# A change to a kernel

A Trainium2 kernel in raw Bass. Each change is traced through the code before it is run; then its result is given, and at the end why.

## The inputs

From the reference program:

~~~python
kernel_name = 'mk_conv_preact_d2_conv_nchw256_4965d5'
~~~

The reference program's inputs, by name, type and shape:

~~~text
x: float32 [8, 256, 56, 56]
L0_conv_dw_off_w: float32 [256, 1, 7, 7]
L0_conv_dw_off_b: float32 [256]
L0_conv_pw_off_w: float32 [18, 256, 1, 1]
L0_conv_pw_off_b: float32 [18]
L0_conv_dw_msk_w: float32 [256, 1, 7, 7]
L0_conv_dw_msk_b: float32 [256]
L0_conv_pw_msk_w: float32 [9, 256, 1, 1]
L0_conv_pw_msk_b: float32 [9]
L0_conv_weight: float32 [256, 256, 3, 3]
L0_conv_bias: float32 [256]
L1_conv_conv_w: float32 [256, 1024]
L1_conv_gamma: float32 [256]
L1_conv_beta: float32 [256]
~~~

## The kernel

This version passes the check below. Parts that the changes do not touch are left out, as marked.

~~~python
from contextlib import ExitStack
# ... lines 2 to 7 stand in the diff
ACT = mybir.ActivationFunctionType
B, C, H, W = 8, 256, 56, 56
P = 128
CH = C // P
HW = H * W
ROWS = 8
NG = H // ROWS
GP = ROWS * W
TROWS = 2
NT = ROWS // TROWS
TP = TROWS * W
K = 9
# ... lines 20 to 31 stand in the diff
SPLIT = 5 * NT
UH = H // 2
# ... lines 34 to 48 stand in the diff
    with ExitStack() as ctx:
        def sb(name, shape, dt=F32):
            return ctx.enter_context(nc.sbuf_tensor(name, shape, dt))
# ... lines 52 to 58 stand in the diff
        bias_s = sb("bias_s", [P, CH])
        gamma_s = sb("gamma_s", [P, CH])
        beta_s = sb("beta_s", [P, CH])
        ident = sb("ident", [P, P])
        sel = sb("sel", [P, NO])
# ... lines 64 to 72 stand in the diff
        clamped = sb("clamped", [TP, NT, 2 * K])
        cell_i = sb("cell_i", [TP, NT, 2 * K], I32)
# ... lines 75 to 87 left out
        slots_all = sb("slots", [P, SLOTS, 4, C])
        slots = slots_all[0:TP]
        comb = sb("comb", [TP, SBUFS, C])
# ... lines 91 to 99 stand in the diff
        ybuf = sb("ybuf", [P, 2, GP])
        st_y = sb("st_y", [P, CH, B * NG, 6])
        bn = sb("bn", [P, CH, 8])
        banks = [ctx.enter_context(nc.psum_tensor(f"bank{i}", [P, 512], F32)) for i in range(8)]
# ... lines 104 to 118 stand in the diff
        z_ready = sem("z_ready")
        z_copied = sem("z_copied")
        off_ready = sem("off_ready")
        front_dve = sem("front_dve")
        idx_ready = sem("idx_ready")
        idx_staged = sem("idx_staged")
        slot_claimed = sem("slot_claimed")
        sp_passed, dve_passed, pe_passed = sem("sp_passed"), sem("dve_passed"), sem("pe_passed")
# ... lines 127 to 131 left out
        combined = sem("combined")
        comb_read = sem("comb_read")
        samp_ready = sem("samp_ready")
        samp_copied = sem("samp_copied")
# ... lines 136 to 142 stand in the diff
        x1_normed = sem("x1_normed")
        x1_extended = sem("x1_extended")
        y_mm = sem("y_mm")
        y_chain = sem("y_chain")
        y_ready = sem("y_ready")
        rows_free = sem("rows_free")
        ybuf_free = sem("ybuf_free")
# ... lines 150 to 167 stand in the diff
            return n // NT, n % NT
# ... lines 169 to 186 stand in the diff
            last_front()
            second_image(B - 2)
# ... lines 189 to 196 left out
        def _(sp):
# ... lines 198 to 213 left out
            ):
                sp.dma_start(dst, src).then_inc(loaded, 16)
# ... lines 216 to 238 stand in the diff
                        sp.sem_inc(sp_passed, 1)
# ... lines 240 to 257 stand in the diff
                    sp.dma_start(x1_v[bass.ds(bb, 1), :, :, bass.ds(j * GP, GP)]
# ... lines 259 to 301 stand in the diff
                    return
                g = bb * NG + j
                ring = g % RING
                pool.wait_ge(idx_ready, g + 1 + PRIMED)
                def stage_indices(buf, n_staged):
                    nc.gpsimd.tensor_copy(buf[:].rearrange("p t k -> p (t k)"),
                                          idx_ring[:, bass.ds(ring, 1), :].rearrange("p a n -> p (a n)"))\
# ... lines 309 to 315 stand in the diff
                        stage_indices(idx_b, 2)
                    buf = idx_a if n < SPLIT else idx_b
                    pool.wait_ge(combined, after_combined(g, n - SLOTS))
                    pool.sem_inc(slot_claimed, 1)
                    pool.indirect_dma_start(
                        slots[:, n % SLOTS, :, :].rearrange("p s c -> p (s c)"), None,
                        tables[bp].rearrange("e s c -> e (s c)"),
                        bass.IndirectOffsetOnAxis(ap=buf[:, t, k:k + 1], axis=0),
                    ).then_inc(gathered[n % SLOTS], 16)
# ... lines 325 to 339 stand in the diff
            dve.sem_inc(combined, SLOTS)
            dve.wait_ge(setup_dve, 1)
            dve.wait_ge(loaded, N_LOADS * 16)
            for c in range(CH):
                for kx in range(KS):
                    for f, lo, hi in ((0, 0, 2 * K), (1, 2 * K, NO)):
                        n = hi - lo
                        taps = dw_tmp[:, f, c, :].rearrange("p (y x) -> p y x", x=KS)[:, :, kx:kx + 1]
# ... lines 348 to 355 stand in the diff
                                                   dwb_s[:, f, c:c + 1], None, ALU.add)
            last.then_inc(setup_dve, 1)
            src = [l1_tmp[:, i * CH * C:(i + 1) * CH * C].rearrange("p (m o) -> p m o", m=CH) for i in range(3)]
            sums = l1_tmp[:, 3 * CH * C:5 * CH * C].rearrange("p (a m o) -> p a m o", a=2, m=CH)
            scale = 0.5 / 16
# ... lines 361 to 368 left out
            for i, s in ((1, scale), (2, scale), (3, scale), (4, -scale)):
                last = nc.vector.tensor_scalar(w_l1[:, :, i, :], w_l1[:, :, i, :], s, None, ALU.mult)
            last.then_inc(setup_dve, 1)
            dve.wait_ge(setup_pe, 1)
            nc.vector.tensor_tensor(bias_row, off_ps[0:TP, 0:NO], pwb_tmp, ALU.add).then_inc(setup_dve, 1)
            dve.wait_ge(setup_dve, 6)
# ... lines 375 to 380 stand in the diff
                dve.sem_inc(dve_passed, 1)
                nc.vector.bn_aggr(q[:, 0:2], stats).then_inc(s["dve"], 1)
                dve.wait_ge(s["dve"], n * 5 + 1)
                nc.vector.scalar_tensor_tensor(q[:, 1:2], q[:, 0:1], q[:, 0:1], q[:, 1:2],
                                               ALU.mult, ALU.add).then_inc(s["dve"], 1)
                dve.wait_ge(s["pe"], n + 1)
                nc.vector.tensor_copy(q[:, 2:4], stat_ps[kind]).then_inc(s["dve"], 1)
                dve.wait_ge(s["dve"], n * 5 + 3)
                nc.vector.scalar_tensor_tensor(q[:, 6:7], q[:, 2:3], q[:, 2:3], q[:, 3:4],
                                               ALU.mult, ALU.subtract).then_inc(s["dve"], 1)
                dve.wait_ge(s["std"], n + 1)
                nc.vector.reciprocal(q[:, 4:5], q[:, 7:8]).then_inc(s["dve"], 1)
# ... lines 393 to 410 stand in the diff
                def after(i):
                    dve.wait_ge(front_dve, first + i)
                dve.wait_ge(off_ready, f + 1 + PRIMED)
                nc.vector.tensor_tensor(pos[:], off_ps[0:TP, 0:NT * NO].rearrange("p (t o) -> p t o", o=NO),
                                        base[:, bass.ds(j * NT, NT), :], ALU.add).then_inc(front_dve, 1)
# ... lines 416 to 427 left out
                nc.vector.tensor_tensor(frac[:], clamped[:], cell[:], ALU.subtract).then_inc(front_dve, 1)
                nc.vector.scalar_tensor_tensor(row_f[:], cell[:, :, 0:K], float(TS), cell[:, :, K:2 * K],
                                               ALU.mult, ALU.add).then_inc(front_dve, 1)
                after(8)
                nc.vector.tensor_scalar(frac0[:], frac[:], -1.0, 1.0, ALU.mult, ALU.add).then_inc(front_dve, 1)
# ... lines 433 to 439 stand in the diff
                nc.vector.tensor_tensor(my[:, 0], frac0[:, :, 0:K], pos[:, :, 2 * K:NO], ALU.mult)\
                    .then_inc(front_dve, 1)
                after(11)
                for cy in range(2):
                    for cx in range(2):
                        dst = wt_ring[:, bass.ds(ring, 1), 2 * cy + cx, :].rearrange("p a (t k) -> p (a t) k", t=NT)
                        last = nc.vector.tensor_tensor(dst, my[:, cy], (frac if cx else frac0)[:, :, K:2 * K],
# ... lines 447 to 468 left out
            def last_front():
                indices_and_weights(B * NG - 1, NG - 1)
            def step(fb, bb, lb, j, fp, bp, last=False):
# ... lines 472 to 477 stand in the diff
                            second_layer(lb, j, m)
                    return
# ... lines 480 to 485 stand in the diff
                        second_layer(lb, j, Y_AT.index(k - 1))
                if not last:
                    first_tap(g + 1)
                dve.wait_ge(tap_done, g * K + K + PRIMED)
                dve.wait_ge(xres_loaded, g * 16 + 16)
# ... lines 491 to 498 left out
            def second_layer(lb, j, m):
                done = lb * (CH * NG * 3) + j * (CH * 3) + 3 * m
# ... lines 501 to 503 left out
                for odd in range(2):
                    ins = nc.vector.scalar_tensor_tensor(
# ... lines 506 to 540 left out
            for m in range(CH):
                dve.wait_ge(bn_std, 4 * CH)
                nc.vector.tensor_tensor(bn[:, m, 5:6], bn[:, m, 0:1], bn[:, m, 4:5], ALU.mult).then_inc(bn_std, 1)
            for m in range(CH):
                dve.wait_ge(bn_std, 5 * CH)
# ... lines 546 to 556 stand in the diff
            def std(kind, n):
                s, q = norm[kind], nrm[kind]
# ... lines 559 to 574 stand in the diff
                    act.wait_ge(gathered[n % SLOTS], g * (GATHERS // SLOTS * 16) + 16 * (n // SLOTS + 1))
                    act.wait_ge(comb_read, g * GATHERS + (n + 1))
                    nc.scalar.mul(comb[:, n % SBUFS, :], slots[:, n % SLOTS, 0, :], wts0[:, t, k:k + 1])\
                        .then_inc(product, 1)
            def first_tap(g):
# ... lines 580 to 585 left out
                act.wait_ge(wts0_staged, g + 1)
# ... lines 587 to 604 stand in the diff
                    for i in range(ZS):
                        part = slice(32 * i, 32 * i + 32)
# ... lines 607 to 609 left out
                def copy_u():
                    act.wait_ge(u_ready, lb * (NG + 1) + (j + 2))
                    half_rows(bass.ds(j * UR + (1 + UR), UR))
                if lb is not None:
# ... lines 614 to 629 stand in the diff
                            act.wait_ge(samp_ready, g * K + (k + 1))
                        else:
                            act.wait_ge(comb_read, g * GATHERS + (SBUFS + NT * (k + 1)))
                        act.wait_ge(tap_done, g * K + k + PRIMED)
                        nc.scalar.copy(samp[:, c, :], samp_ps[c][:, 0:GP]).then_inc(samp_copied, 1)
                for k in range(K):
                    if k + 1 < K:
# ... lines 637 to 649 stand in the diff
                    nc.scalar.activation(x1img[:, m, cols], x1img[:, m, cols], ACT.Identity,
                                         bias=nrm[f"m{m}"][:, 5:6], scale=nrm[f"m{m}"][:, 4:5])\
                        .then_inc(x1_normed, 1)
# ... lines 653 to 657 left out
            def second_image(b):
# ... lines 659 to 668 left out
                act.wait_ge(y_ready, b * (CH * NG) + PRIMED)
                act.wait_ge(u_ready, b * (NG + 1) + 1)
# ... lines 671 to 677 stand in the diff
            act.wait_ge(bn_std, CH)
            for m in range(CH):
                nc.scalar.activation(bn[:, m, 2:3], bn[:, m, 1:2], ACT.Sqrt, bias=eps_s[:, 0:1], scale=1.0)\
# ... lines 681 to 690 stand in the diff
            pe.wait_ge(loaded, N_LOADS * 16)
            pe.wait_ge(setup_dve, 2)
            for f, lo, hi in ((0, 0, 2 * K), (1, 2 * K, NO)):
                for c in range(CH):
                    last = nc.tensor.matmul(off_ps[0:TP, lo:hi], dwb_wide[:, f, c, :], pw_s[:, c, lo:hi],
# ... lines 696 to 698 left out
            for primed in (rows_turned, off_ready, z_ready, tap_done):
                pe.sem_inc(primed, PRIMED)
            pe.wait_ge(setup_dve, SETUP_DVE)
            def stat(kind, n):
                s = norm[kind]
# ... lines 704 to 736 stand in the diff
                    for t in range(NT):
                        ins = nc.tensor.matmul(off_ps[0:TP, t * NO:(t + 1) * NO],
                                               z_s[:, t * TP:(t + 1) * TP], sel[:], start=True, stop=True)
                    ins.then_inc(off_ready, 1)
# ... lines 741 to 750 stand in the diff
                    if m == 0:
                        pe.wait_ge(y_ready, lb * (CH * NG) + j * CH + PRIMED)
                    else:
                        pe.wait_ge(y_ready, lb * (CH * NG) + j * CH + 1 + PRIMED)
                    for c in range(CH):
                        ins = nc.tensor.matmul(y_ps[:, 0:GP], w_l1[:, c, 0, m * P:(m + 1) * P],
# ... lines 757 to 769 left out
                def turn_samples(k):
                    for c in range(CH):
                        pe.wait_ge(samp_copied, g * (2 * K) + 2 * k + PRIMED)
                        for t in range(NT):
                            n = k * NT + t
                            pe.wait_ge(combined, after_combined(g, n))
                            ins = nc.tensor.transpose(samp_ps[c][:, t * TP:(t + 1) * TP],
# ... lines 777 to 781 left out
                def tap(k):
# ... lines 783 to 785 left out
                    for m in range(CH):
                        for c in range(CH):
                            ins = nc.tensor.matmul(out_ps[m][:, 0:GP], w_def[:, c, k, m * P:(m + 1) * P],
                                                   samp[:, c, :], start=(k == 0 and c == 0),
                                                   stop=(k == K - 1 and c == CH - 1))
                    ins.then_inc(tap_done, 1)
                for k in range(K):
# ... lines 793 to 807 stand in the diff
                    pe.wait_ge(u_copied, b * (4 * (NG + 1) + 1) + PRIMED)
                else:
                    pe.wait_ge(u_copied, b * (4 * (NG + 1) + 1) + piece * 4 + 1 + PRIMED)
                for m in range(CH):
                    for i in range(4 * CH):
                        q, c = i // CH, i % CH
                        pix = x1img[:, c, cols].rearrange("p (r a w d) -> p a d r w", a=2, d=2, w=UH)
                        ins = nc.tensor.matmul(off_ps[:, UCOL + m * UR * UH:UCOL + (m + 1) * UR * UH],
# ... lines 816 to 823 left out
def kernel(**inputs):
# ... lines 825 to 827 left out
    a = {k: np.asarray(v) for k, v in inputs.items()}
# ... lines 829 to 835 stand in the diff
        "dw": np.stack([a["L0_conv_dw_off_w"].reshape(C, KS * KS), a["L0_conv_dw_msk_w"].reshape(C, KS * KS)])
            .reshape(2, CH, P, KS * KS).transpose(2, 0, 1, 3),
# ... lines 838 to 864 left out
~~~

## The check

Each version is built for the chip and then run in the instruction-level simulator with its race detector on. The run must end, and the outputs must be finite and agree with the reference within bounds. A version can fail by a data race, a semaphore race, a deadlock, NaN or inf, wrong values, a read of memory that it has not written, or a refusal by the build. The simulator fills memory that was never written with NaN and refuses most reads of bytes that still belong to an earlier tile.

## Change 1, to the kernel above

~~~diff
--- before.py
+++ after.py
@@ -2,6 +2,7 @@
 import concourse.bass as bass
 from concourse import mybir
 F32 = mybir.dt.float32
+F32R = mybir.dt.float32r
 I32 = mybir.dt.int32
 U32 = mybir.dt.uint32
 ALU = mybir.AluOpType
@@ -20,12 +21,18 @@
 NO = 3 * K
 KS = 7
 PAD = KS // 2
-WP = W + 2 * PAD
 ZS = 4
-ZX = W + ZS - 1
+ZX = W + ZS
 ZW = ROWS * ZX
-TS = H + 2
-TE = -(-TS * TS // TP) * TP
+ABOVE = ROWS - PAD
+NP = (ABOVE + H + PAD) // ROWS
+WR = ROWS + 2 * PAD
+WC = W + 2 * PAD + 2
+TS = W + 2
+TR = NP * ROWS + 1
+TE = TR * TS
+WRITTEN = NP * 64
+ZEROS = 6
 GATHERS = K * NT
 SLOTS = 9
 SBUFS = 6
@@ -34,15 +41,16 @@
 UR = ROWS // 2
 UP = UH + 2
 UCOL = 128
-Y_AT = (4, 5)
+U_AT = 0
+Z_AT = K - KS
+Y_AT = (1, 3)
 RING = NG + 1
 EPS = 1e-5
 PRIMED = 1
-def build(nc, x, pw, pwb, dw, dwb, wdef, bias, wl1, gamma, beta, ident_in, sel_in, gavg_in, grid_in, out):
+def build(nc, x, xp, pw, pwb, dw, dwb, wdef, bias, wl1, gamma, beta, ident_in, sel_in, gavg_in, grid_in, out):
     tables = [nc.dram_tensor(f"table{i}", (TE, 4, C), F32, kind="Internal").ap() for i in range(2)]
     x1_d = nc.dram_tensor("x1_d", (B, C, HW), F32, kind="Internal").ap()
     y_d = nc.dram_tensor("y_d", (B, C, HW), F32, kind="Internal").ap()
-    x_v = x.rearrange("b (m p) h w -> b p m (h w)", p=P)
     x1_v = x1_d.rearrange("b (m p) n -> b p m n", p=P)
     y_v = y_d.rearrange("b (m p) n -> b p m n", p=P)
     out_v = out.rearrange("b (m p) h w -> b p m (h w)", p=P)
@@ -52,7 +60,8 @@
         def sem(name):
             return ctx.enter_context(nc.semaphore(name))
         w_def = sb("w_def", [P, CH, K, C])
-        w_z = sb("w_z", [P, CH, KS, 2, P])
+        w_zh = sb("w_zh", [P, CH, KS, 2, P], F32R)
+        w_zl = sb("w_zl", [P, CH, KS, 2, P], F32R)
         w_l1 = sb("w_l1", [P, CH, 5, C])
         pw_s = sb("pw_s", [P, CH, NO])
         dwb_s = sb("dwb_s", [P, 2, CH])
@@ -64,9 +73,14 @@
         gavg = sb("gavg", [P, P])
         base = sb("base", [TP, NG * NT, NO])
         eps_s = sb("eps_s", [P, 1])
-        raw = sb("raw", [P, HW])
-        xpad = sb("xpad", [P, CH, WP, ZX + ZS])
-        stage = sb("stage", [P, CH, ROWS, W])
+        raw = sb("raw", [P, CH, ROWS, W])
+        ahead = sb("ahead", [P, CH, GP])
+        keep = sb("keep", [P, NG])
+        edge_b = sb("edge_b", [P, CH, NG])
+        low_b = sb("low_b", [P, CH])
+        xn = sb("xn", [P, CH, ROWS, W])
+        win_h = sb("win_h", [P, CH, WR, WC], F32R)
+        win_l = sb("win_l", [P, CH, WR, WC], F32R)
         rows_t = sb("rows_t", [W, ROWS, C])
         z_s = sb("z_s", [P, GP])
         pos = sb("pos", [TP, NT, NO])
@@ -91,9 +105,10 @@
         samp = sb("samp", [P, CH, GP])
         xres = sb("xres", [P, CH, GP])
         x1img = sb("x1img", [P, CH, HW + GP])
-        st_n = sb("st_n", [P, NG, 6])
+        NORMS = ("n0", "n1", "m0", "m1")
+        st_n = sb("st_n", [P, CH, NG, 6])
         st_m = sb("st_m", [P, CH, NG, 6])
-        nrm = {k: sb(f"nrm_{k}", [P, 8]) for k in ("n", "m0", "m1")}
+        nrm = {k: sb(f"nrm_{k}", [P, 8]) for k in NORMS}
         upad = sb("upad", [P, CH, 1 + UR * (NG + 1), UP])
         vert = sb("vert", [P, ROWS, UP])
         resized = sb("resized", [P, ROWS, W])
@@ -104,15 +119,23 @@
         z_ps, out_ps, samp_ps, y_ps = banks[0], banks[2:4], banks[4:6], banks[1]
         off_ps, rows_ps = banks[6], banks[7]
         u_ps = off_ps[:, UCOL:UCOL + CH * UR * UH].rearrange("p (m r w) -> p m r w", m=CH, w=UH)
-        stat_ps = {"n": off_ps[:, 496:498], "m0": off_ps[:, 500:502], "m1": off_ps[:, 504:506]}
+        stat_ps = {k: off_ps[:, 496 + 4 * i:498 + 4 * i] for i, k in enumerate(NORMS)}
         loaded = sem("loaded")
         setup_dve = sem("setup_dve")
         setup_pe = sem("setup_pe")
         zero_src = sem("zero_src")
         zeroed = sem("zeroed")
         raw_loaded = sem("raw_loaded")
-        norm = {k: {s: sem(f"{k}_{s}") for s in ("dve", "pe", "std", "ready", "done")} for k in ("n", "m0", "m1")}
-        staged = sem("staged")
+        norm = {k: {s: sem(f"{k}_{s}") for s in ("dve", "pe", "std", "ready")} for k in NORMS}
+        edges_ready = sem("edges_ready")
+        img0_loaded = sem("img0_loaded")
+        ahead_loaded = sem("ahead_loaded")
+        ahead_read = sem("ahead_read")
+        shifted = sem("shifted")
+        low_ready = sem("low_ready")
+        xn_ready = sem("xn_ready")
+        high_ready = sem("high_ready")
+        rest_ready = sem("rest_ready")
         rows_turned = sem("rows_turned")
         rows_copied = sem("rows_copied")
         table_written = [sem(f"table_written{i}") for i in range(2)]
@@ -136,7 +159,6 @@
         tap_done = sem("tap_done")
         xres_loaded = sem("xres_loaded")
         x1_ready = sem("x1_ready")
-        x1_stats = sem("x1_stats")
         x1_stored = sem("x1_stored")
         u_ready = sem("u_ready")
         u_copied = sem("u_copied")
@@ -150,18 +172,26 @@
         y_stored = [sem(f"y_stored{i}") for i in range(2)]
         bn_chain = sem("bn_chain")
         bn_std = sem("bn_std")
-        in_y = [sem(f"in_y{m}") for m in range(CH)]
-        in_x1 = [sem(f"in_x1{m}") for m in range(CH)]
+        in_y = [sem(f"in_y{i}") for i in range(4)]
+        in_x1 = [sem(f"in_x1{i}") for i in range(4)]
         relu_done = sem("relu_done")
         sum_done = sem("sum_done")
-        out_stored = [sem(f"out_stored{m}") for m in range(CH)]
+        out_stored = [sem(f"out_stored{i}") for i in range(4)]
+        QP = HW // 2
+        def y_quarter(i):
+            return slots_flat[:, i * QP:(i + 1) * QP]
+        def x1_quarter(i):
+            return x1img[:, i // 2, i % 2 * QP:(i % 2 + 1) * QP]
         N_LOADS = 16
-        SETUP_DVE = 7
+        SETUP_DVE = 10
         l1_tmp = slots_all[:, 0:6, :, :].rearrange("p s a c -> p (s a c)")
-        zeros = slots_all[:, 6:9, :, :].rearrange("p s a c -> p (s a c)")
+        slots_flat = slots_all[:].rearrange("p s a c -> p (s a c)")
+        zeros = slots_flat[:, 5 * CH * C:5 * CH * C + C]
+        img0 = slots_flat[:, SLOTS * 4 * C - CH * HW:].rearrange("p (j m n) -> p j m n", j=NG, m=CH)
         dw_tmp = x1img[:, 0, 0:2 * CH * KS * KS].rearrange("p (f c k) -> p f c k", f=2, c=CH)
         pwb_tmp = x1img[0:TP, 0, 512:512 + NO]
-        grid_tmp = x1img[0:TP, 1, 0:NG * NT * NO].rearrange("p (t o) -> p t o", o=NO)
+        w_z = x1img[:, 1, 0:CH * KS * 2 * P].rearrange("p (c k h n) -> p c k h n", c=CH, k=KS, h=2)
+        grid_tmp = x1img[0:TP, 0, 2100:2100 + NG * NT * NO].rearrange("p (t o) -> p t o", o=NO)
         dwb_wide = x1img[:, 0, 1024:1024 + 2 * CH * TP].rearrange("p (f c n) -> p f c n", f=2, c=CH)
         bias_row = x1img[0:TP, 0, 2048:2048 + NO]
         def gather_no(n):
@@ -169,18 +199,18 @@
         def after_combined(g, n):
             return g * GATHERS + (SLOTS + n + 1)
         def schedule(eng, norm_image, second_image, step, first_tap=lambda g: None, last_front=lambda: None):
-            norm_image(0)
+            norm_image(0, 0)
             step(0, None, None, 0, 0, None)
             with eng.Fori(1, NG) as j:
                 step(0, None, None, j, 0, None)
-            norm_image(1)
+            norm_image(1, 1)
             first_tap(0)
             with eng.Fori(0, NG) as j:
                 step(1, 0, None, j, 1, 0)
             with eng.Fori(0, (B - 2) // 2) as pair:
                 for i in range(2):
                     b = pair * 2 + (i + 1)
-                    norm_image(b + 1)
+                    norm_image(b + 1, i)
                     second_image(b - 1)
                     with eng.Fori(0, NG) as j:
                         step(b + 1, b, b - 1, j, i, 1 - i)
@@ -216,23 +246,56 @@
             for i in range(3):
                 sp.dma_start(l1_tmp[:, i * CH * C:(i + 1) * CH * C].rearrange("p (m o) -> p m o", m=CH),
                              wl1[1 + i].rearrange("(m p) o -> p m o", p=P)).then_inc(loaded, 16)
+            sp.dma_start(img0, x[0:NG].rearrange("g p m n -> p g m n")).then_inc(img0_loaded, 16)
             sp.wait_ge(zero_src, 1)
             for table in tables:
-                sp.dma_start(table.rearrange("(p n) s c -> p n (s c)", p=TP),
-                             slots[:, SLOTS - 1:SLOTS].rearrange("p n s c -> p n (s c)")
-                             .broadcast_to((TP, TE // TP, 4 * C))).then_inc(zeroed, 16)
-            def norm_image(b):
-                for c in range(CH):
-                    sp.wait_ge(norm["n"]["done"], 2 * b + c + PRIMED)
-                    sp.dma_start(raw[:, :], x_v[bass.ds(b, 1), :, c, :].rearrange("b p n -> p (b n)"))\
-                        .then_inc(raw_loaded, 16)
+                rows = table.rearrange("(r e) s c -> r e s c", e=TS)
+                for dy in range(2):
+                    for dx in range(2):
+                        span = rows[1 - dy:TR - dy, :, 2 * dy + dx, :]
+                        span = span[:, TS - 2:TS, :] if dx else span[:, 0:TS:TS - 1, :]
+                        sp.dma_start(span, zeros[0:TR - 1, :].rearrange("p (a c) -> p a c", a=1)
+                                     .broadcast_to((TR - 1, 2, C))).then_inc(zeroed, 16)
+                    sp.dma_start(rows[dy * (TR - 1), :, 2 * dy:2 * dy + 2, :],
+                                 zeros[0:TS, :].rearrange("p (a c) -> p a c", a=1).broadcast_to((TS, 2, C)))\
+                        .then_inc(zeroed, 16)
+            def load_piece(n):
+                sp.wait_ge(xn_ready, n + PRIMED)
+                sp.sem_inc(sp_passed, 1)
+                sp.dma_start(raw[:].rearrange("p m r w -> p (m r w)"),
+                             xp[bass.ds(n % (B * NP), 1)].rearrange("a p n -> p (a n)")).then_inc(raw_loaded, 16)
+            def store_rows(fb, piece, fp):
+                n = fb * NP + piece
+                sp.wait_ge(rows_copied, n * 4 + 4 + PRIMED)
+                if not isinstance(fb, int):
+                    sp.wait_ge(combined, (fb - 1) * (NG * GATHERS) + SLOTS)
+                for dy in range(2):
+                    for dx in range(2):
+                        rows = tables[fp].rearrange("(r e) s c -> r e s c", e=TS)
+                        span = rows[bass.ds(piece * ROWS + (1 - dy), ROWS), 1 - dx:1 - dx + W, 2 * dy + dx, :]
+                        sp.dma_start(span.rearrange("r e c -> e r c"), rows_t[:])\
+                            .then_inc(table_written[fp], 16)
+            def rows_stored(fb, piece, fp):
+                sp.wait_ge(table_written[fp], fb // 2 * WRITTEN + (piece * 64 + 64))
+                sp.sem_inc(rows_free, 1)
+            def norm_image(b, fp):
+                load_piece(b * NP + 1)
+                store_rows(b, 0, fp)
+                rows_stored(b, 0, fp)
             def step(fb, bb, lb, j, fp, bp, last=False):
                 if bb is not None:
                     g = bb * NG + j
                     sp.wait_ge(x1_ready, g * 2 + PRIMED)
                     sp.sem_inc(sp_passed, 1)
-                    sp.dma_start(xres[:], x_v[bass.ds(bb, 1), :, :, bass.ds(j * GP, GP)]
-                                 .rearrange("b p m n -> p (b m) n")).then_inc(xres_loaded, 16)
+                    sp.dma_start(xres[:], x[bass.ds(g, 1)].rearrange("b p m n -> p (b m) n"))\
+                        .then_inc(xres_loaded, 16)
+                if fb is not None:
+                    f = fb * NG + j
+                    load_piece(fb * NP + j + 2)
+                    sp.wait_ge(ahead_read, f + PRIMED)
+                    sp.sem_inc(sp_passed, 1)
+                    sp.dma_start(ahead[:], x[bass.ds((f + NG) % (B * NG), 1)].rearrange("b p m n -> p (b m) n"))\
+                        .then_inc(ahead_loaded, 16)
                 if lb is not None:
                     for m in range(CH):
                         sp.wait_ge(y_ready, lb * (CH * NG) + j * CH + (m + 1) + PRIMED)
@@ -240,18 +303,7 @@
                         sp.dma_start(y_v[bass.ds(lb, 1), :, m, bass.ds(j * GP, GP)]
                                      .rearrange("b p n -> p (b n)"), ybuf[:, m, :]).then_inc(y_stored[m], 16)
                 if fb is not None:
-                    f = fb * NG + j
-                    first_two = isinstance(fb, int)
-                    sp.wait_ge(rows_copied, f * 4 + 4 + PRIMED)
-                    sp.wait_ge(zeroed, 2 * 16)
-                    if not first_two:
-                        sp.wait_ge(combined, (fb - 1) * (NG * GATHERS) + SLOTS)
-                    for dy in range(2):
-                        for dx in range(2):
-                            first = j * (ROWS * TS) + ((1 - dy) * TS + (1 - dx))
-                            span = tables[fp][bass.ds(first, ROWS * TS), 2 * dy + dx, :]
-                            sp.dma_start(span.rearrange("(r e) c -> e r c", e=TS)[0:W], rows_t[:])\
-                                .then_inc(table_written[fp], 16)
+                    store_rows(fb, j + 1, fp)
                 if bb is not None:
                     sp.wait_ge(x1_ready, g * 2 + 2 + PRIMED)
                     sp.sem_inc(sp_passed, 1)
@@ -259,43 +311,47 @@
                                  .rearrange("b p m n -> p (b m) n"),
                                  x1img[:, :, bass.ds(j * GP, GP)]).then_inc(x1_stored, 16)
                 if fb is not None:
-                    sp.wait_ge(table_written[fp], fb // 2 * (NG * 64) + (j * 64 + 64))
-                    sp.sem_inc(rows_free, 1)
+                    rows_stored(fb, j + 1, fp)
                 if lb is not None:
                     for m in range(CH):
                         sp.wait_ge(y_stored[m], lb * (NG * 16) + (j * 16 + 16))
                         sp.sem_inc(ybuf_free, 1)
             def second_image(b):
                 pass
+            load_piece(0)
             schedule(sp, norm_image, second_image, step)
             for i in range(2):
                 sp.wait_ge(y_stored[i], B * NG * 16)
             sp.wait_ge(x1_stored, B * NG * 16)
             sp.wait_ge(y_mm, B * CH * NG)
-            def load_half(b, m):
-                sp.dma_start(xpad[:, m].rearrange("p h w -> p (h w)")[:, 0:HW],
-                             y_v[bass.ds(b, 1), :, m, :].rearrange("b p n -> p (b n)")).then_inc(in_y[m], 16)
-                sp.dma_start(x1img[:, m, 0:HW],
-                             x1_v[bass.ds(b, 1), :, m, :].rearrange("b p n -> p (b n)")).then_inc(in_x1[m], 16)
-            def store_half(b, m):
-                sp.wait_ge(sum_done, b * CH + (m + 1))
-                sp.dma_start(out_v[bass.ds(b, 1), :, m, :].rearrange("b p n -> p (b n)"),
-                             x1img[:, m, 0:HW]).then_inc(out_stored[m], 16)
-            for m in range(CH):
-                load_half(0, m)
+            def load_quarter(b, i):
+                m, cols = i // 2, slice(i % 2 * QP, i % 2 * QP + QP)
+                sp.dma_start(y_quarter(i), y_v[bass.ds(b, 1), :, m, cols].rearrange("b p n -> p (b n)"))\
+                    .then_inc(in_y[i], 16)
+                sp.dma_start(x1_quarter(i), x1_v[bass.ds(b, 1), :, m, cols].rearrange("b p n -> p (b n)"))\
+                    .then_inc(in_x1[i], 16)
+            def store_quarter(b, i):
+                m, cols = i // 2, slice(i % 2 * QP, i % 2 * QP + QP)
+                sp.wait_ge(sum_done, b * 4 + (i + 1))
+                sp.dma_start(out_v[bass.ds(b, 1), :, m, cols].rearrange("b p n -> p (b n)"), x1_quarter(i))\
+                    .then_inc(out_stored[i], 16)
+            for i in range(4):
+                load_quarter(0, i)
             with sp.Fori(0, B - 1) as b:
-                for m in range(CH):
-                    store_half(b, m)
-                for m in range(CH):
-                    sp.wait_ge(out_stored[m], b * 16 + 16)
-                    load_half(b + 1, m)
-            for m in range(CH):
-                store_half(B - 1, m)
-            for m in range(CH):
-                sp.wait_ge(out_stored[m], B * 16)
+                for i in range(4):
+                    store_quarter(b, i)
+                    if i >= 1:
+                        sp.wait_ge(out_stored[i - 1], b * 16 + 16)
+                        load_quarter(b + 1, i - 1)
+                sp.wait_ge(out_stored[3], b * 16 + 16)
+                load_quarter(b + 1, 3)
+            for i in range(4):
+                store_quarter(B - 1, i)
+            for i in range(4):
+                sp.wait_ge(out_stored[i], B * 16)
         @block.gpsimd
         def _(pool):
-            def norm_image(b):
+            def norm_image(b, fp):
                 pass
             def step(fb, bb, lb, j, fp, bp, last=False):
                 if bb is None:
@@ -309,7 +365,7 @@
                         .then_inc(idx_staged, 1)
                     pool.wait_ge(idx_staged, g * 2 + n_staged)
                 stage_indices(idx_a, 1)
-                pool.wait_ge(table_written[bp], bb // 2 * (NG * 64) + NG * 64)
+                pool.wait_ge(table_written[bp], bb // 2 * WRITTEN + WRITTEN)
                 for n in range(GATHERS):
                     k, t = gather_no(n)
                     if n == SPLIT:
@@ -325,15 +381,18 @@
             def second_image(b):
                 pass
             pool.wait_ge(setup_dve, SETUP_DVE)
-            pool.wait_ge(zeroed, 2 * 16)
+            pool.wait_ge(zeroed, 2 * ZEROS * 16)
             schedule(pool, norm_image, second_image, step)
         @block.vector
         def _(dve):
-            for primed in (x1_ready, idx_ready, y_ready):
+            for primed in (x1_ready, idx_ready, y_ready, ahead_read, rest_ready):
                 dve.sem_inc(primed, PRIMED)
             nc.vector.memset(zeros, 0.0).then_inc(zero_src, 1)
-            nc.vector.memset(xpad[:].rearrange("p m h w -> p (m h w)"), 0.0)
-            nc.vector.memset(w_z[:].rearrange("p m k h n -> p (m k h n)"), 0.0)
+            for win in (win_h, win_l):
+                nc.vector.memset(win[:].rearrange("p m h w -> p (m h w)"), 0.0)
+            nc.vector.memset(w_z.rearrange("p m k h n -> p (m k h n)"), 0.0)
+            nc.vector.memset(keep[:, 0:NG - 1], 1.0)
+            nc.vector.memset(keep[:, NG - 1:NG], 0.0)
             nc.vector.memset(z_s[:], 0.0)
             nc.vector.memset(eps_s[:], EPS)
             nc.vector.memset(dwb_wide.rearrange("p f c n -> p (f c n)"), 0.0).then_inc(setup_dve, 1)
@@ -348,8 +407,6 @@
                         dst = w_z[:, c, :, kx // 4, 32 * (kx % 4) + lo:32 * (kx % 4) + hi]
                         nc.vector.tensor_tensor(dst, pw_s[:, c:c + 1, lo:hi].broadcast_to((P, KS, n)),
                                                 taps.broadcast_to((P, KS, n)), ALU.mult)
-                    if kx == KS - 1 and c == CH - 1:
-                        break
             for f in range(2):
                 for c in range(CH):
                     last = nc.vector.tensor_scalar(dwb_wide[:, f, c, :], dwb_wide[:, f, c, :],
@@ -375,6 +432,15 @@
             nc.vector.tensor_tensor(base[:], grid_tmp,
                                     bias_row.rearrange("p (a o) -> p a o", a=1).broadcast_to((TP, NG * NT, NO)),
                                     ALU.add).then_inc(setup_dve, 1)
+            dve.wait_ge(setup_dve, 7)
+            nc.vector.tensor_copy(w_zh[:], w_z).then_inc(setup_dve, 1)
+            dve.wait_ge(setup_dve, 8)
+            nc.vector.tensor_tensor(w_zl[:], w_z, w_zh[:].bitcast(F32), ALU.subtract).then_inc(setup_dve, 1)
+            dve.wait_ge(img0_loaded, 16)
+            for j in range(NG):
+                for m in range(CH):
+                    last = nc.vector.bn_stats(st_n[:, m, j, :], img0[:, j, m, :])
+            last.then_inc(setup_dve, 1)
             dve.wait_ge(setup_dve, SETUP_DVE)
             def norm_chain(kind, stats, n):
                 s, q = norm[kind], nrm[kind]
@@ -393,18 +459,27 @@
                 dve.wait_ge(s["dve"], n * 5 + 5)
                 nc.vector.tensor_scalar(q[:, 5:6], q[:, 2:3], q[:, 4:5], -1.0,
                                         ALU.mult, ALU.mult).then_inc(s["ready"], 1)
-            def norm_image(b):
-                for c in range(CH):
-                    dve.wait_ge(raw_loaded, b * 32 + 16 * (c + 1))
-                    for i in range(NG):
-                        last = nc.vector.bn_stats(st_n[:, i, :], raw[:, i * GP:(i + 1) * GP])
-                    last.then_inc(x1_stats, 1)
-                    dve.wait_ge(x1_stats, b * 2 + (c + 1))
-                    if c == 0:
-                        dve.wait_ge(norm["n"]["done"], 2 * b + PRIMED)
-                    else:
-                        dve.wait_ge(norm["n"]["done"], 2 * b + 1 + PRIMED)
-                    norm_chain("n", st_n[:].rearrange("p a b -> p (a b)"), b * 2 + c)
+            def norm_image(b, fp):
+                dve.wait_ge(ahead_read, b * NG + PRIMED)
+                dve.wait_ge(xn_ready, b * NP + PRIMED)
+                for m in range(CH):
+                    kind = f"n{m}"
+                    norm_chain(kind, st_n[:, m].rearrange("p a b -> p (a b)"), b)
+                    dve.wait_ge(norm[kind]["ready"], b + 1)
+                    nc.vector.tensor_scalar(edge_b[:, m, :], keep[:], nrm[kind][:, 5:6], None, ALU.mult)\
+                        .then_inc(edges_ready, 1)
+                split(b * NP)
+            def split(n):
+                dve.wait_ge(high_ready, n + 1 + PRIMED)
+                nc.vector.tensor_tensor(win_l[:, :, WR - ROWS:WR, PAD:PAD + W], xn[:],
+                                        win_h[:, :, WR - ROWS:WR, PAD:PAD + W].bitcast(F32), ALU.subtract)\
+                    .then_inc(rest_ready, 1)
+            def look_ahead(f, j):
+                dve.wait_ge(ahead_loaded, f * 16 + 16)
+                for m in range(CH):
+                    ins = nc.vector.bn_stats(st_n[:, m, bass.ds(j, 1), :].rearrange("p a b -> p (a b)"),
+                                             ahead[:, m, :])
+                ins.then_inc(ahead_read, 1)
             def indices_and_weights(f, j):
                 steps = 11
                 first = f * steps
@@ -433,7 +508,7 @@
                 ring = f % RING
                 nc.vector.tensor_scalar(
                     idx_ring[:, bass.ds(ring, 1), :].rearrange("p a (t k) -> p (a t) k", t=NT), row_f[:],
-                    float(TS + 1), None, ALU.add)
+                    float((ABOVE + 1) * TS + 1), None, ALU.add)
                 nc.vector.tensor_tensor(my[:, 1], frac[:, :, 0:K], pos[:, :, 2 * K:NO], ALU.mult)\
                     .then_inc(front_dve, 1)
                 after(9)
@@ -472,6 +547,9 @@
                 last_group = (j + (NG - 1)) % NG
                 if fb is not None and bb is None and not isinstance(j, int):
                     indices_and_weights(fb * NG + j - 1, last_group)
+                if fb is not None and bb is None:
+                    split(fb * NP + j + 1)
+                    look_ahead(fb * NG + j, j)
                 if bb is None:
                     if lb is not None:
                         for m in range(CH):
@@ -480,6 +558,10 @@
                 g = bb * NG + j
                 for k in range(1, K):
                     combine(g, k)
+                    if fb is not None and k == 1:
+                        split(fb * NP + j + 1)
+                    if fb is not None and k == 6:
+                        look_ahead(fb * NG + j, j)
                     if fb is not None and k == 4:
                         indices_and_weights(fb * NG + j - 1, last_group)
                     if lb is not None and k - 1 in Y_AT:
@@ -546,11 +628,10 @@
                 nc.vector.tensor_tensor(bn[:, m, 6:7], beta_s[:, m:m + 1], bn[:, m, 5:6], ALU.subtract)\
                     .then_inc(bn_std, 1)
             with dve.Fori(0, B) as b:
-                for m in range(CH):
-                    dve.wait_ge(relu_done, b * CH + (m + 1))
-                    dve.wait_ge(in_x1[m], b * 16 + 16)
-                    nc.vector.tensor_tensor(x1img[:, m, 0:HW], x1img[:, m, 0:HW],
-                                            xpad[:, m].rearrange("p h w -> p (h w)")[:, 0:HW], ALU.add)\
+                for i in range(4):
+                    dve.wait_ge(relu_done, b * 4 + (i + 1))
+                    dve.wait_ge(in_x1[i], b * 16 + 16)
+                    nc.vector.tensor_tensor(x1_quarter(i), x1_quarter(i), y_quarter(i), ALU.add)\
                         .then_inc(sum_done, 1)
         @block.scalar
         def _(act):
@@ -559,16 +640,53 @@
                 act.wait_ge(s["dve"], n * 5 + 4)
                 nc.scalar.activation(q[:, 7:8], q[:, 6:7], ACT.Sqrt, bias=eps_s[:, 0:1], scale=-1.0)\
                     .then_inc(s["std"], 1)
-            def norm_image(b):
-                for c in range(CH):
-                    n = b * 2 + c
-                    std("n", n)
-                    act.wait_ge(norm["n"]["ready"], n + 1)
+            def copy_rows(n, q):
+                act.wait_ge(rows_turned, n * 4 + (q + 1) + PRIMED)
+                if q == 0:
+                    act.wait_ge(rows_free, n + PRIMED)
+                nc.scalar.copy(rows_t[:, 2 * q:2 * q + 2, :],
+                               rows_ps[0:W, :].rearrange("p (r c) -> p r c", r=2)).then_inc(rows_copied, 1)
+            def take_piece(b, piece):
+                n = b * NP + piece
+                act.wait_ge(raw_loaded, n * 16 + 16)
+                act.wait_ge(rows_turned, n * 4 + PRIMED)
+                act.wait_ge(rest_ready, n + PRIMED)
+                for m in range(CH):
+                    scale, shift = nrm[f"n{m}"][:, 4:5], nrm[f"n{m}"][:, 5:6]
+                    if isinstance(piece, int):
+                        nc.scalar.copy(xn[:, m, 0:ABOVE, :], raw[:, m, 0:ABOVE, :])
+                        ins = nc.scalar.activation(xn[:, m, ABOVE:ROWS, :], raw[:, m, ABOVE:ROWS, :],
+                                                   ACT.Identity, bias=shift, scale=scale)
+                    else:
+                        if m == 0:
+                            act.wait_ge(xn_ready, n + PRIMED)
+                            nc.scalar.copy(low_b[:].rearrange("p (m a) -> p m a", a=1),
+                                           edge_b[:, :, bass.ds(piece - 1, 1)]).then_inc(low_ready, 1)
+                        nc.scalar.activation(xn[:, m, 0:ABOVE, :], raw[:, m, 0:ABOVE, :],
+                                             ACT.Identity, bias=shift, scale=scale)
+                        if m == 0:
+                            act.wait_ge(low_ready, b * NG + piece)
+                        ins = nc.scalar.activation(xn[:, m, ABOVE:ROWS, :], raw[:, m, ABOVE:ROWS, :],
+                                                   ACT.Identity, bias=low_b[:, m:m + 1], scale=scale)
+                ins.then_inc(xn_ready, 1)
+                if not isinstance(piece, int):
+                    act.wait_ge(z_ready, b * NG + (piece - 1) + PRIMED)
+                    act.wait_ge(high_ready, n + PRIMED)
+                    for win in (win_h, win_l):
+                        ins = nc.scalar.copy(win[:, :, 0:WR - ROWS, :], win[:, :, ROWS:WR, :].bitcast(F32))
+                    ins.then_inc(shifted, 1)
+                    act.wait_ge(shifted, b * NG + piece)
+                else:
                     act.wait_ge(z_ready, b * NG + PRIMED)
-                    nc.scalar.activation(xpad[:, c, PAD:PAD + H, PAD:PAD + W],
-                                         raw[:].rearrange("p (h w) -> p h w", w=W), ACT.Identity,
-                                         bias=nrm["n"][:, 5:6], scale=nrm["n"][:, 4:5])\
-                        .then_inc(norm["n"]["done"], 1)
+                act.wait_ge(xn_ready, n + 1 + PRIMED)
+                nc.scalar.copy(win_h[:, :, WR - ROWS:WR, PAD:PAD + W], xn[:]).then_inc(high_ready, 1)
+            def norm_image(b, fp):
+                for m in range(CH):
+                    std(f"n{m}", b)
+                act.wait_ge(edges_ready, b * CH + CH)
+                take_piece(b, 0)
+                for q in range(4):
+                    copy_rows(b * NP, q)
             def products(g, k):
                 for t in range(NT):
                     n = k * NT + t
@@ -587,18 +705,6 @@
                 products(g, 0)
             def step(fb, bb, lb, j, fp, bp, last=False):
                 f = None if fb is None else fb * NG + j
-                def stage_rows():
-                    act.wait_ge(norm["n"]["done"], fb * 2 + 2 + PRIMED)
-                    act.wait_ge(rows_turned, f * 4 + PRIMED)
-                    for c in range(CH):
-                        nc.scalar.copy(stage[:, c], xpad[:, c, bass.ds(j * ROWS + PAD, ROWS), PAD:PAD + W])\
-                            .then_inc(staged, 1)
-                def copy_rows(q):
-                    act.wait_ge(rows_turned, f * 4 + (q + 1) + PRIMED)
-                    if q == 0:
-                        act.wait_ge(rows_free, f + PRIMED)
-                    nc.scalar.copy(rows_t[:, 2 * q:2 * q + 2, :],
-                                   rows_ps[0:W, :].rearrange("p (r c) -> p r c", r=2)).then_inc(rows_copied, 1)
                 def copy_z():
                     act.wait_ge(z_ready, f + 1 + PRIMED)
                     act.wait_ge(off_ready, f + PRIMED)
@@ -614,16 +720,14 @@
                     normalise(lb, bass.ds(j * GP + GP, GP))
                 if bb is None:
                     if fb is not None:
-                        stage_rows()
+                        take_piece(fb, j + 1)
                         for q in range(4):
-                            copy_rows(q)
+                            copy_rows(fb * NP + j + 1, q)
                         copy_z()
                     if lb is not None:
                         copy_u()
                     return
                 g = bb * NG + j
-                if fb is not None:
-                    stage_rows()
                 def copy_samples(k):
                     for c in range(CH):
                         if c == 0:
@@ -637,13 +741,15 @@
                         products(g, k + 1)
                     elif not last:
                         first_tap(g + 1)
+                    if fb is not None and k == 0:
+                        take_piece(fb, j + 1)
                     copy_samples(k)
                     if fb is not None:
-                        if k < 4:
-                            copy_rows(k)
-                        if k == KS - 1:
+                        if Z_AT <= k < Z_AT + 4:
+                            copy_rows(fb * NP + j + 1, k - Z_AT)
+                        if k == Z_AT + KS - 1:
                             copy_z()
-                    if lb is not None and k == 2:
+                    if lb is not None and k == U_AT:
                         copy_u()
             def normalise(b, cols):
                 for m in range(CH):
@@ -671,7 +777,7 @@
                 half_rows(slice(1, 1 + UR))
                 act.wait_ge(u_copied, b * (4 * (NG + 1) + 1) + 4 + PRIMED)
                 nc.scalar.copy(upad[:, :, 0, :], upad[:, :, 1, :]).then_inc(u_copied, 1)
-            for primed in (norm["n"]["done"], x1_normed, u_copied, rows_copied, z_copied, samp_copied):
+            for primed in (xn_ready, high_ready, x1_normed, u_copied, rows_copied, z_copied, samp_copied):
                 act.sem_inc(primed, PRIMED)
             act.wait_ge(setup_dve, 1)
             schedule(act, norm_image, second_image, step, first_tap)
@@ -681,10 +787,10 @@
                     .then_inc(bn_std, 1)
             act.wait_ge(bn_std, 6 * CH)
             with act.Fori(0, B) as b:
-                for m in range(CH):
-                    act.wait_ge(in_y[m], b * 16 + 16)
-                    y = xpad[:, m].rearrange("p h w -> p (h w)")[:, 0:HW]
-                    nc.scalar.activation(y, y, ACT.Relu, bias=bn[:, m, 6:7], scale=bn[:, m, 4:5])\
+                for i in range(4):
+                    act.wait_ge(in_y[i], b * 16 + 16)
+                    nc.scalar.activation(y_quarter(i), y_quarter(i), ACT.Relu, bias=bn[:, i // 2, 6:7],
+                                         scale=bn[:, i // 2, 4:5])\
                         .then_inc(relu_done, 1)
         @block.tensor
         def _(pe):
@@ -704,33 +810,36 @@
                 pe.wait_ge(s["dve"], n * 5 + 2)
                 nc.tensor.matmul(stat_ps[kind], gavg[:], nrm[kind][:, 0:2], start=True, stop=True)\
                     .then_inc(s["pe"], 1)
-            def norm_image(b):
-                for c in range(CH):
-                    stat("n", b * 2 + c)
+            def turn_rows(n, q):
+                if q == 0:
+                    pe.wait_ge(xn_ready, n + 1 + PRIMED)
+                pe.wait_ge(rows_copied, n * 4 + q + PRIMED)
+                pe.sem_inc(pe_passed, 1)
+                for r in range(2):
+                    for c in range(CH):
+                        ins = nc.tensor.transpose(rows_ps[0:W, r * C + c * P:r * C + (c + 1) * P],
+                                                  xn[:, c, 2 * q + r, :], ident[:])
+                ins.then_inc(rows_turned, 1)
+            def norm_image(b, fp):
+                for m in range(CH):
+                    stat(f"n{m}", b)
+                for q in range(4):
+                    turn_rows(b * NP, q)
             def step(fb, bb, lb, j, fp, bp, last=False):
                 f = None if fb is None else fb * NG + j
                 def z_rows(ky):
                     if ky == 0:
-                        pe.wait_ge(norm["n"]["done"], fb * 2 + 2 + PRIMED)
+                        pe.wait_ge(rest_ready, fb * NP + j + 2 + PRIMED)
                         pe.wait_ge(z_copied, f * ZS + PRIMED)
                     for h in range(2):
                         for c in range(CH):
-                            rhs = xpad[:, c, bass.ds(j * ROWS + ky, ROWS), ZS * h:ZS * h + ZX]
-                            ins = nc.tensor.matmul(z_ps[:, 0:ZW], w_z[:, c, ky, h, :], rhs,
-                                                   start=(ky == 0 and h == 0 and c == 0),
-                                                   stop=(ky == KS - 1 and h == 1 and c == CH - 1))
+                            for i, (w, win) in enumerate(((w_zh, win_h), (w_zh, win_l), (w_zl, win_h))):
+                                ins = nc.tensor.matmul(z_ps[:, 0:ZW], w[:, c, ky, h, :],
+                                                       win[:, c, ky:ky + ROWS, ZS * h:ZS * h + ZX],
+                                                       start=(ky == 0 and h == 0 and c == 0 and i == 0),
+                                                       stop=(ky == KS - 1 and h == 1 and c == CH - 1 and i == 2))
                     if ky == KS - 1:
                         ins.then_inc(z_ready, 1)
-                def turn_rows(q):
-                    if q == 0:
-                        pe.wait_ge(staged, f * 2 + 2)
-                    pe.wait_ge(rows_copied, f * 4 + q + PRIMED)
-                    pe.sem_inc(pe_passed, 1)
-                    for r in range(2):
-                        for c in range(CH):
-                            ins = nc.tensor.transpose(rows_ps[0:W, r * C + c * P:r * C + (c + 1) * P],
-                                                      stage[:, c, 2 * q + r, :], ident[:])
-                    ins.then_inc(rows_turned, 1)
                 def offsets():
                     pe.wait_ge(z_copied, f * ZS + ZS + PRIMED)
                     pe.wait_ge(idx_ready, f + PRIMED)
@@ -741,10 +850,9 @@
                 def front(i):
                     if fb is None or i < 0:
                         return
-                    if i < KS:
-                        z_rows(i)
                     if i < 4:
-                        turn_rows(i)
+                        turn_rows(fb * NP + j + 1, i)
+                    z_rows(i)
                 def second_rows():
                     half_rows(lb, j + 1, bass.ds(j * GP + GP, GP))
                 def second_layer(m):
@@ -793,15 +901,15 @@
                     turn_samples(k)
                     if k >= 1:
                         tap(k - 1)
-                    front(k)
+                    front(k - Z_AT)
                     if lb is not None:
-                        if k == 2:
+                        if k == U_AT:
                             second_rows()
                         if k in Y_AT:
                             second_layer(Y_AT.index(k))
-                    if fb is not None and k == K - 1:
-                        offsets()
                 tap(K - 1)
+                if fb is not None:
+                    offsets()
             def half_rows(b, piece, cols):
                 pe.wait_ge(x1_normed, b * (2 * NG + 2) + piece * 2 + 2 + PRIMED)
                 if isinstance(piece, int):
@@ -829,7 +937,9 @@
     off_w = a["L0_conv_pw_off_w"].reshape(K, 2, C)
     off_b = a["L0_conv_pw_off_b"].reshape(K, 2)
     arrays = {
-        "x": a["x"],
+        "x": a["x"].reshape(B, CH, P, NG, GP).transpose(0, 3, 2, 1, 4).reshape(B * NG, P, CH, GP),
+        "xp": np.pad(a["x"], ((0, 0), (0, 0), (ABOVE, NP * ROWS - ABOVE - H), (0, 0)))
+            .reshape(B, CH, P, NP, GP).transpose(0, 3, 2, 1, 4).reshape(B * NP, P, CH * GP),
         "pw": np.concatenate([off_w[:, 0], off_w[:, 1], a["L0_conv_pw_msk_w"].reshape(K, C)]).T
             .reshape(CH, P, NO).transpose(1, 0, 2),
         "pwb": np.concatenate([off_b[:, 0], off_b[:, 1], a["L0_conv_pw_msk_b"]]),
~~~

### Trace

1. The hunks in diff order.
- Constants: ZX 59 to 60, WP gone. New: ABOVE=5, NP=8, WR=14, WC=64, TR=65, WRITTEN=512, ZEROS=6; TS stays 58 and TE becomes 3770. U_AT, Z_AT=2 and Y_AT move.
- `build` takes `xp`; `x_v` is gone.
- SBUF: `w_zh`/`w_zl` F32R replace `w_z`. `raw` shrinks. `ahead`, `keep`, `edge_b`, `low_b`, `xn`, `win_h`, `win_l` are new. `xpad` and `stage` go.
- Statistics: four norm kinds, with `stat_ps` at 496 to 510 of bank 6.
- Semaphores: `low_ready`, `shifted`, `xn_ready`, `high_ready`, `rest_ready`, `edges_ready`, `ahead_*` and `img0_loaded` are new; `staged`, `done` and `x1_stats` go.
- Aliases: `zeros`, `img0`, `w_z`, `grid_tmp`, and quarters for the last phase.
- SP: edge zeroing, piece loads, row stores, look-ahead, quarters.
- DVE: split, look_ahead, setup 8 to 10, new index offset.
- ACT: `take_piece`, `copy_rows`.
- PE: three F32R products per z tap, rows turned from `xn`.
- Host: layouts of `x` and `xp`.

2. Space. Removed per partition: `xpad` 31248, old `raw` 12544, `stage` 3584, `w_z` 14336, in all 61712 bytes. Added: `w_zh`+`w_zl` 28672, windows 2*7168=14336, `raw`, `ahead` and `xn` 3*3584=10752, small ones about 100, in all near 53900. The total shrinks.

3. Do the aliases collide? `l1_tmp` is used in the printed lines up to 5*512=2560. `zeros` is 2560:2816. `img0` starts at 9216-6272=2944. `w_z` needs 2*7*2*128=3584 and x1img has 3136+448=3584. `grid_tmp` is 2100:2856, `bias_row` 2048:2075, `dwb_wide` 1024:1472. All are disjoint. Gathers into the slots wait for `setup_dve` 10 and `zeroed` 192 (2 tables of 4+2 DMAs, times 16), which closes the reuse.

4. Table geometry. A store puts padded row R-1+dy and column e-1+dx at (R, e). Padded row = image row + 5, so R=y+6 and e=x+1, which matches `float((ABOVE + 1) * TS + 1)`. Stores cover rows 1-dy..64-dy and columns 1-dx..56-dx. The zeros cover columns 0 and 57 (dx=0) or 56 and 57 (dx=1), and row 0 or 64. They are disjoint from the stores, so dropping SP's wait on `zeroed` exposes no overlap. Pieces 0 to 7 give 8*64=512=WRITTEN.

5. Operands of z: columns 4h to 4h+60, at most 64=WC; 8*60=480 fp32, within one bank of 512, the limit in the Trainium skill's PSUM page. Both operands of each product are F32R and are written as F32R by `tensor_copy`, `tensor_tensor` or `nc.scalar.copy`. The Trainium skill does not say whether a memset into that type is refused, so a small doubt remains.

6. Setup counts. The old last value 7 belongs to `base`. Then `w_zh` gives 8, `w_zl` gives 9 and the last `bn_stats` gives 10. The waits 7, 8 and SETUP_DVE=10 agree.

7. First image, norm. SP: `load_piece(0)` waits `xn_ready` >= 1, which is primed; `load_piece(1)` waits for 2. DVE waits `ahead_read` >= 1 and `xn_ready` >= 1, both primed, then runs both chains and raises `edges_ready` to 2. ACT waits b*CH+CH=2, then `take_piece(0, 0)`: raw_loaded 16, rows_turned 1, rest_ready 1. The int branch copies the five pad rows and normalises three. `xn_ready` becomes 2, `high_ready` 2. DVE's `split(0)` waits `high_ready` >= 2 and lifts `rest_ready` to 2. PE turns four pairs and rows_turned reaches 5. Nothing blocks.

8. First step. `schedule` calls `step(0, None, None, 0, 0, None)` with a literal 0 for j. ACT takes the `bb is None` path and runs `take_piece(fb, j + 1)`, so piece = 0+1 = 1. Which branch does it take? The test is `if isinstance(piece, int):`, and 1 is a Python int. The branch meant for pad piece 0 runs for piece 1: its rows 0..4, which are image rows 3..7, are copied with `nc.scalar.copy` and stay un-normalised. The else arm holding `.then_inc(low_ready, 1)` is not emitted. The second test, `if not isinstance(piece, int):`, is false too, so the window is not shifted and `shifted` stays 0.

9. Does that step still finish? Waits for n=1: raw_loaded 32, rows_turned 5, rest_ready 2, z_ready 1, xn_ready 3. All are met. `high_ready` becomes 3, DVE's `split(1)` waits for 3 and gives rest_ready 3. PE's z_rows(0) waits 0+0+2+1=3, met. So z is computed from a wrong window, rows 0..5 still zero, and z_ready becomes 2. No hang yet, but values are already wrong.

10. Second step, inside `eng.Fori(1, NG)`, j=1 as a loop value. On ACT piece = j+1 = 2 is not an int. For m=0: `xn_ready` >= 2+1=3 is met; the copy to `low_b` raises `low_ready` from 0 to 1. Then `act.wait_ge(low_ready, b * NG + piece)` asks for 0*7+2=2. Could another engine raise it? The only printed increment is the one in this else arm on ACT, and `low_ready` is in no `primed` list shown (ACT primes xn_ready, high_ready, x1_normed, u_copied, rows_copied, z_copied, samp_copied). ACT's next increment lies behind this wait. The value is 1 and the wait needs 2.

11. Does the count recover if piece starts elsewhere? The formula b*NG+piece assumes increments for pieces 1..7 of each image. Image 0 gives only pieces 2..7, so the shortage of one is permanent. `shifted` has the same shortage: its wait would be 2 against 1. Pieces 1..7 of later images run wholly in loops, but are never reached.

12. What else could strike before this? Is `xn` overwritten for piece 1 while it is being read? rows_turned 5 and rest_ready 2 order PE's and DVE's reads first. Is `win_h` overwritten under `split(0)`? rest_ready 2 covers that. `raw` is reloaded only after `xn_ready` >= n+1. `rows_t` waits on `rows_free`, whose priming stands in lines not shown. Bank 6 `stat_ps` exchanges between PE and DVE alternate through `s["dve"]` and `s["pe"]`. None of these races.

13. Weighing. The hang at ACT's `low_ready` wait in j=1 of image 0 is certain on every schedule. With ACT stopped, `xn_ready` stays at 3, so SP's load of piece 3 and PE's next turn wait for ever. The wrong window of step 0 comes earlier, but the outputs are never compared. A build refusal over the F32R memset is only possible. The expected result is a deadlock.

Verdict before the run: it deadlocks (chance of passing: 3 in 100).

### Result

The version was refused by the build.

~~~text
AssertionError: memset: ap has dtype dt.float32r, which MEMSET cannot write (the compiler back end fails NEFF generation with NCC_IXCG864, an ISA check); memset a float32 bitcast of the access pattern instead, ap.bitcast(dt.float32), which fills it with the constant's float32 bits (a float32r matmul truncates the low 12 mantissa bits of whatever the tile holds)
  line 972, in kernel: build(nc, *args, out)
  line 386, in build: @block.vector
  line 392, in _: nc.vector.memset(win[:].rearrange("p m h w -> p (m h w)"), 0.0)
~~~

## Trying a fix

The message refuses a memset whose access pattern has dtype float32r. Line 392 is the `memset` in the loop `for win in (win_h, win_l):`. Change 1 declares both windows with `F32R`, and the memset passes them at that dtype. Step 5 of the trace left this open as a doubt. The zeros must stay, since the padding columns rely on them, so the repair fills a float32 view of the same bytes. No other printed memset has an `F32R` target.

Behind it lies the hang of steps 8 and 10: `take_piece` takes any Python int for piece 0, so the literal piece 1 of image 0 loses its shift and its `low_ready` and `shifted` increments. Both tests must also ask for `piece == 0`. Mending them there leaves `schedule` alone.

~~~diff
--- before.py
+++ after.py
@@ -390,5 +390,5 @@
             nc.vector.memset(zeros, 0.0).then_inc(zero_src, 1)
             for win in (win_h, win_l):
-                nc.vector.memset(win[:].rearrange("p m h w -> p (m h w)"), 0.0)
+                nc.vector.memset(win[:].rearrange("p m h w -> p (m h w)").bitcast(F32), 0.0)
             nc.vector.memset(w_z.rearrange("p m k h n -> p (m k h n)"), 0.0)
             nc.vector.memset(keep[:, 0:NG - 1], 1.0)
@@ -654,5 +654,5 @@
                 for m in range(CH):
                     scale, shift = nrm[f"n{m}"][:, 4:5], nrm[f"n{m}"][:, 5:6]
-                    if isinstance(piece, int):
+                    if isinstance(piece, int) and piece == 0:
                         nc.scalar.copy(xn[:, m, 0:ABOVE, :], raw[:, m, 0:ABOVE, :])
                         ins = nc.scalar.activation(xn[:, m, ABOVE:ROWS, :], raw[:, m, ABOVE:ROWS, :],
@@ -670,5 +670,5 @@
                                                    ACT.Identity, bias=low_b[:, m:m + 1], scale=scale)
                 ins.then_inc(xn_ready, 1)
-                if not isinstance(piece, int):
+                if not (isinstance(piece, int) and piece == 0):
                     act.wait_ge(z_ready, b * NG + (piece - 1) + PRIMED)
                     act.wait_ge(high_ready, n + PRIMED)
~~~

The view has the dtype that the message asks for, and zero has the same bits in both types. Piece 1 of image 0 now raises `low_ready` and `shifted` to 1, and its waits ask for 0*7+1=1; piece 2 asks for 2 and finds 2. Its `z_ready` wait needs 1, which is primed, and `high_ready` needs 2, which piece 0 gave. What remains is a fault not yet reached: a refusal of another `F32R` operand, or a race in the last phase. A pass is likely. Chance of passing: 77 in 100.

The patched version passed the check.

The pass confirms that the float32 view is accepted and that the patched version ends with right outputs; it was not run on a chip. No run had the memset hunk without the `take_piece` hunks, so the hang they remove rests on the code alone. The patch cures both faults and gives up nothing of the change. Instead of testing `piece`, `norm_image` could tell `take_piece` that it is the padded first piece.

## Why change 1 failed

The rule comes from the message: MEMSET cannot write float32r, and the ISA check named there would refuse it. Before the change, the memset at this place cleared `xpad`, a plain `sb` tensor of default F32. The patched line is a cure, as the same bytes get the bits of 0.0.

The second fault has its own rule. A Python `isinstance` test decides at build time which instructions are emitted, so it tells a literal from a loop value and does not single out piece 0. No run showed the resulting hang; it follows from the code.

The trace in hindsight. Step 5 went wrong. It left the memset into F32R as "a small doubt", and step 13 then ranked the refusal as "only possible". The step had checked the copies and subtractions that write F32R tensors and had singled out the memset, but did not settle that one writer. The printed code gave no clear sign: the change puts `.bitcast(F32)` where an elementwise instruction reads an F32R tensor, but not where one writes it, and those other writes stand in the patched version. A refusal at build also precedes any hang, so it needed weighing first.

Steps 8, 10 and 11 hold by the code. That hang was never reached, because the build stopped first, and the patched version removes it.

Step 2 undercounts the small tensors: with `st_n` and `nrm` they grow by 292 bytes, to 54052 in all, still below 61712.

To carry over. When a change gives a buffer, new or existing, the dtype float32r, check the instruction kind of each of its writers, the clearing memset included: the builder refuses MEMSET on float32r, and its message names a float32 bitcast of the same access pattern as the way to write those bytes.
